# Second-pass edge loads merged from per-pair slots into per-group columns and stored products, with new slot semaphore counts

A Trainium2 kernel in raw Bass, reviewed for correctness before it was run.

## The reference

~~~python
import numpy as np
import jax
import jax.numpy as jnp
def _softmax(x, axis=-1):
    return jax.nn.softmax(x, axis=axis)
def _gelu(x):
    return jax.nn.gelu(x, approximate=True)
def _silu(x):
    return jax.nn.silu(x)
def _sigmoid(x):
    return jax.nn.sigmoid(x)
def _layernorm(x, axis=-1, eps=1e-05):
    m = jnp.mean(x, axis=axis, keepdims=True)
    v = jnp.var(x, axis=axis, keepdims=True)
    return (x - m) / jnp.sqrt(v + eps)
def _scatter_add(tgt, idx, src, axis=0):
    return tgt.at[idx].add(src)
def _segment_sum(src, seg, n):
    return jax.ops.segment_sum(src, seg, n)
kernel_name = 'mk_gnn_resnorm_d2_gnn_r8_8e4340'
def setup_inputs(seed: int=0):
    np.random.seed(seed)
    _w = jnp.asarray
    def _rec_inputs():
        import jax
        import jax.numpy as jnp
        _gk = jax.random.key(seed)
        x = -0.0003713 + 1 * jax.random.normal(jax.random.fold_in(_gk, 1), (6250, 256), jnp.float32)
        _s = jax.random.randint(jax.random.fold_in(_gk, 2), (50000,), 0, 6250, jnp.int32)
        _d = jax.random.randint(jax.random.fold_in(_gk, 3), (50000,), 0, 6250, jnp.int32)
        _loop = jnp.arange(6250, dtype=jnp.int32)
        src = jnp.concatenate([_s, _d, _loop])
        dst = jnp.concatenate([_d, _s, _loop])
        _o = jnp.argsort(dst, stable=True)
        src = src[_o]
        dst = dst[_o]
        edge_attr_256 = 5.93493e-05 + 1.00006 * jax.random.normal(jax.random.fold_in(_gk, 11), (106250, 256), jnp.float32)
        return (x, src, dst, edge_attr_256)
    x, src, dst, edge_attr_256 = _rec_inputs()
    def _L0_gnn_setup():
        import jax, jax.numpy as jnp
        import numpy as np
        N, E, D = (6250, 37500, 256)
        BN_EPS = 1e-05
        def _bn(z, gamma, beta, mean, var):
            return (z - mean) * jax.lax.rsqrt(var + BN_EPS) * gamma + beta
        key = jax.random.key(seed)
        ks = jax.random.split(key, 8)
        s = 1.0 / np.sqrt(D)
        return {'x': jax.random.normal(ks[0], (N, D), dtype=jnp.float32), 'edge_index': jax.random.randint(ks[1], (2, E), 0, N, dtype=jnp.int64), 'edge_attr': jax.random.normal(ks[2], (E, D), dtype=jnp.float32), 'W1': jax.random.normal(ks[3], (D, D), dtype=jnp.float32) * s, 'b1': jnp.zeros((D,), jnp.float32), 'W2': jax.random.normal(ks[4], (D, D), dtype=jnp.float32) * s, 'b2': jnp.zeros((D,), jnp.float32), 'bn1_gamma': jnp.ones((D,), jnp.float32), 'bn1_beta': jnp.zeros((D,), jnp.float32), 'bn1_mean': jnp.zeros((D,), jnp.float32), 'bn1_var': jnp.ones((D,), jnp.float32), 'bn2_gamma': jnp.ones((D,), jnp.float32), 'bn2_beta': jnp.zeros((D,), jnp.float32), 'bn2_mean': jnp.zeros((D,), jnp.float32), 'bn2_var': jnp.ones((D,), jnp.float32)}
    _L0_gnn_all = _L0_gnn_setup()
    _L0_gnn_in = {k: v for k, v in _L0_gnn_all.items() if k in ('W1', 'b1', 'W2', 'b2', 'bn1_gamma', 'bn1_beta', 'bn1_mean', 'bn1_var', 'bn2_gamma', 'bn2_beta', 'bn2_mean', 'bn2_var')}
    del _L0_gnn_all
    def _L1_gnn_setup():
        import jax, jax.numpy as jnp
        import numpy as np
        N, E, D = (2500, 40000, 256)
        EPS = 1e-05
        def _layer_norm(x, gamma, beta):
            mu = jnp.mean(x, axis=-1, keepdims=True)
            var = jnp.mean(jnp.square(x - mu), axis=-1, keepdims=True)
            return (x - mu) * jax.lax.rsqrt(var + EPS) * gamma + beta
        key = jax.random.key(seed)
        ks = jax.random.split(key, 12)
        s = 1.0 / np.sqrt(D)
        s2 = 1.0 / np.sqrt(2 * D)
        return {'node_embeddings': jax.random.normal(ks[0], (N, D), jnp.float32), 'edge_index': jax.random.randint(ks[1], (2, E), 0, N, jnp.int64), 'edge_embeddings': jax.random.normal(ks[2], (E, D), jnp.float32), 'W1m': jax.random.uniform(ks[3], (D, D), jnp.float32, -s, s), 'b1m': jnp.zeros((D,), jnp.float32), 'W2m': jax.random.uniform(ks[4], (D, D), jnp.float32, -s, s), 'b2m': jnp.zeros((D,), jnp.float32), 'W1u': jax.random.uniform(ks[5], (D, 2 * D), jnp.float32, -s, s), 'b1u': jnp.zeros((2 * D,), jnp.float32), 'W2u': jax.random.uniform(ks[6], (2 * D, D), jnp.float32, -s2, s2), 'b2u': jnp.zeros((D,), jnp.float32), 'gamma': jnp.ones((D,), jnp.float32), 'beta': jnp.zeros((D,), jnp.float32)}
    _L1_gnn_all = _L1_gnn_setup()
    _L1_gnn_in = {k: v for k, v in _L1_gnn_all.items() if k in ('W1m', 'b1m', 'W2m', 'b2m', 'W1u', 'b1u', 'W2u', 'b2u', 'gamma', 'beta')}
    del _L1_gnn_all
    return {'x': x, 'src': src, 'dst': dst, 'edge_attr_256': edge_attr_256, 'L0_gnn_W1': _L0_gnn_in['W1'], 'L0_gnn_b1': _L0_gnn_in['b1'], 'L0_gnn_W2': _L0_gnn_in['W2'], 'L0_gnn_b2': _L0_gnn_in['b2'], 'L0_gnn_bn1_gamma': _L0_gnn_in['bn1_gamma'], 'L0_gnn_bn1_beta': _L0_gnn_in['bn1_beta'], 'L0_gnn_bn1_mean': _L0_gnn_in['bn1_mean'], 'L0_gnn_bn1_var': _L0_gnn_in['bn1_var'], 'L0_gnn_bn2_gamma': _L0_gnn_in['bn2_gamma'], 'L0_gnn_bn2_beta': _L0_gnn_in['bn2_beta'], 'L0_gnn_bn2_mean': _L0_gnn_in['bn2_mean'], 'L0_gnn_bn2_var': _L0_gnn_in['bn2_var'], 'L1_gnn_W1m': _L1_gnn_in['W1m'], 'L1_gnn_b1m': _L1_gnn_in['b1m'], 'L1_gnn_W2m': _L1_gnn_in['W2m'], 'L1_gnn_b2m': _L1_gnn_in['b2m'], 'L1_gnn_W1u': _L1_gnn_in['W1u'], 'L1_gnn_b1u': _L1_gnn_in['b1u'], 'L1_gnn_W2u': _L1_gnn_in['W2u'], 'L1_gnn_b2u': _L1_gnn_in['b2u'], 'L1_gnn_gamma': _L1_gnn_in['gamma'], 'L1_gnn_beta': _L1_gnn_in['beta']}
def reference(x, src, dst, edge_attr_256, L0_gnn_W1, L0_gnn_b1, L0_gnn_W2, L0_gnn_b2, L0_gnn_bn1_gamma, L0_gnn_bn1_beta, L0_gnn_bn1_mean, L0_gnn_bn1_var, L0_gnn_bn2_gamma, L0_gnn_bn2_beta, L0_gnn_bn2_mean, L0_gnn_bn2_var, L1_gnn_W1m, L1_gnn_b1m, L1_gnn_W2m, L1_gnn_b2m, L1_gnn_W1u, L1_gnn_b1u, L1_gnn_W2u, L1_gnn_b2u, L1_gnn_gamma, L1_gnn_beta):
    import jax
    import jax.numpy as jnp
    def _L0_gnn_ref(x, edge_index, edge_attr, W1, b1, W2, b2, bn1_gamma, bn1_beta, bn1_mean, bn1_var, bn2_gamma, bn2_beta, bn2_mean, bn2_var):
        import jax, jax.numpy as jnp
        import numpy as np
        N, E, D = (6250, 37500, 256)
        BN_EPS = 1e-05
        def _bn(z, gamma, beta, mean, var):
            return (z - mean) * jax.lax.rsqrt(var + BN_EPS) * gamma + beta
        src, dst = (edge_index[0], edge_index[1])
        msg = jax.nn.relu(x[src] + edge_attr)
        agg = jax.ops.segment_sum(msg, dst, num_segments=x.shape[0])
        conv_out = x + agg
        h = x + conv_out
        f = _bn(h, bn1_gamma, bn1_beta, bn1_mean, bn1_var)
        f = jax.nn.gelu(f @ W1.T + b1, approximate=False)
        f = f @ W2.T + b2
        return _bn(h + f, bn2_gamma, bn2_beta, bn2_mean, bn2_var)
    def _L1_gnn_ref(node_embeddings, edge_index, edge_embeddings, W1m, b1m, W2m, b2m, W1u, b1u, W2u, b2u, gamma, beta):
        import jax, jax.numpy as jnp
        import numpy as np
        N, E, D = (2500, 40000, 256)
        EPS = 1e-05
        def _layer_norm(x, gamma, beta):
            mu = jnp.mean(x, axis=-1, keepdims=True)
            var = jnp.mean(jnp.square(x - mu), axis=-1, keepdims=True)
            return (x - mu) * jax.lax.rsqrt(var + EPS) * gamma + beta
        src = edge_index[0]
        dst = edge_index[1]
        n = node_embeddings.shape[0]
        h = node_embeddings[src] + edge_embeddings
        h = jax.nn.gelu(h @ W1m + b1m, approximate=False)
        messages = h @ W2m + b2m
        agg = jax.ops.segment_sum(messages, dst, num_segments=n)
        deg = jax.ops.segment_sum(jnp.ones((dst.shape[0], 1), node_embeddings.dtype), dst, num_segments=n)
        agg = agg / jnp.maximum(deg, 1.0)
        u = jax.nn.gelu(agg @ W1u + b1u, approximate=False) @ W2u + b2u
        return _layer_norm(node_embeddings + u, gamma, beta)
    edge_index = jnp.stack([src, dst])
    x = _layernorm(x + _L0_gnn_ref(x, edge_index, edge_attr_256, L0_gnn_W1, L0_gnn_b1, L0_gnn_W2, L0_gnn_b2, L0_gnn_bn1_gamma, L0_gnn_bn1_beta, L0_gnn_bn1_mean, L0_gnn_bn1_var, L0_gnn_bn2_gamma, L0_gnn_bn2_beta, L0_gnn_bn2_mean, L0_gnn_bn2_var), axis=-1)
    x = _layernorm(x + _L1_gnn_ref(x, edge_index, edge_attr_256, L1_gnn_W1m, L1_gnn_b1m, L1_gnn_W2m, L1_gnn_b2m, L1_gnn_W1u, L1_gnn_b1u, L1_gnn_W2u, L1_gnn_b2u, L1_gnn_gamma, L1_gnn_beta), axis=-1)
    return x
_drawn_inputs = setup_inputs
def setup_inputs(seed=0):
    import zlib
    import numpy as np
    out = dict(_drawn_inputs(seed))
    spreads = {'L0_gnn_b1': (0.0, 0.8),
     'L0_gnn_b2': (0.0, 0.633),
     'L0_gnn_bn1_gamma': (1.0, 0.2),
     'L0_gnn_bn1_beta': (0.0, 0.8),
     'L0_gnn_bn1_mean': (0.0, 0.8),
     'L0_gnn_bn1_var': (1.0, 0.2),
     'L0_gnn_bn2_gamma': (1.0, 0.2),
     'L0_gnn_bn2_beta': (0.0, 0.789),
     'L0_gnn_bn2_mean': (0.0, 0.692),
     'L0_gnn_bn2_var': (1.0, 0.2),
     'L1_gnn_b1m': (0.0, 0.8),
     'L1_gnn_b2m': (0.0, 0.8),
     'L1_gnn_b1u': (0.0, 0.531),
     'L1_gnn_b2u': (0.0, 0.304),
     'L1_gnn_gamma': (1.0, 0.2),
     'L1_gnn_beta': (0.0, 0.1)}
    factors = {'L1_gnn_W1m': 4.119, 'L1_gnn_W2m': 2.903, 'L1_gnn_W1u': 2.812}
    for name, (base, spread) in spreads.items():
        noise = np.random.default_rng([zlib.crc32(name.encode()), seed]).standard_normal(out[name].shape)
        drawn = base * np.exp(spread * noise) if base else spread * noise
        out[name] = jnp.asarray(drawn.astype(out[name].dtype))
    for name, factor in factors.items():
        out[name] = (out[name] * factor).astype(out[name].dtype)
    return out
~~~

## The kernel before

This version passed the check below.

Parts that the change does not touch are left out, as marked.

~~~python
from collections import namedtuple
from contextlib import ExitStack
import numpy as np
import concourse.bass as bass
from concourse import mybir
ALU = mybir.AluOpType
ACT = mybir.ActivationFunctionType
AX_X = mybir.AxisListType.X
F32 = mybir.dt.float32
F32R = mybir.dt.float32r
I32 = mybir.dt.int32
P = 128
D = 256
KD = D // P
TILES = 8
PAIRS = TILES // 2
GROUP = TILES * P
WIN = 80
CHUNK = 242
BLK = 2
ROUND = 16
PER_ROUND = ROUND // PAIRS
ERING = 8
AHEAD = 3
ZBANKS = 4
EPS = 1e-5
OUTSIDE = -1.0e6
RSQRT_GUESS = 1597463007.0
VT = ["L0_b1", "L0_b2", "bn1_gamma", "bn1_beta", "bn1_mean", "bn1_var",
      "bn2_gamma", "bn2_beta", "bn2_mean", "bn2_var", "b2m", "b2u", "b1u_lo", "b1u_hi"]
VR = ["b1m", "gamma", "beta"]
A_AT, B_AT = 24, 30
STAGES_A = dict(xt=-10, xc=1, h=0, hx=2, z1=1, d0=1, d1=2, d1b=3, d1c=4, d2=5, g=3, z2=4, u=7, uT=8, y0=8, y1=9, st=10, dev0=11, dev1=12,
                x1=13, yr=14, xa=15, xb=16, y=16, xab=18)
STAGES_B = dict(xa=0, xb=8, over=-1, q=0, v0=3, g0=4, v1=7, g=8, w0=11, w1=12, r=13, dev0=16, dev1=17, t=20, t1=21, s=22, s1=23, ss=24,
                o=33, out=35)
DEV_A, DEV_B = 19, 17
ENDING = 80
NO = -10 ** 6
LAST_A = dict(
# ... lines 41 to 48 left out
LAST_B = dict(
# ... lines 50 to 55 left out
LAST_SUMS = 7
COPIES = (None, -16, -14, -11, -6, -3, 3)
TURNS = (-16, -14, -12, -8, -3, 0, 10)
ADDITIONS = (-16, -14, -12, -10, -5, -2, 2)
EARLY = 2
MADE_EARLY = tuple(range(3, 31, 4))
LAST_PAIRS = (0, 2, 4, 5)
ROOTS = ((-2, 0), (-1, 0), (-2, 1), (0, 0), (-1, 1), (1, 0), (0, 1), (1, 1))
# ... lines 64 to 84 left out
def build(nc, x, xT, src, dst, edge, edgeT, w1T, w2T, w1m, w2mT, w1u, w2u, vt, vr, out):
    N = x.shape[0]
    E = edge.shape[0]
    full = E // GROUP
    G = -(-E // GROUP)
    M = G * PAIRS
    repeated = G * GROUP - E
    NW = -(-N // WIN)
    NPAD = N + WIN
    R = N // CHUNK
    ROUNDS = R + 1
    left = N - R * CHUNK
    C = R + 2
    H2 = w1u.shape[1]
    KH = H2 // P
    TURN = 512 - (KD + 1) * WIN
# ... lines 101 to 104 left out
    LOOP_A, LOOP_B = (3, ROUNDS - 1), (4, ROUNDS - 1)
    A_END, B_END = M + max(LAST_A["degrees"]), M + max(n for places in LAST_B.values() for n in places if n is not None)
    LAST = C - 5
    def due(stage, at, stages, last, i, s):
        places = last.get(stage, (None,) * 5)
        found = []
        if stage in stages:
            q, r = divmod(at + stages[stage], ROUND)
            if r == s and (not known(i) or 0 <= i - q < LAST or LAST <= i - q < R and places[i - q - LAST] is None):
                found = [i - q]
        return found + [LAST + e for e, n in enumerate(places) if known(i) and n is not None and M + n == i * ROUND + s]
    def due_a(stage, i, s):
        return due(stage, A_AT, STAGES_A, LAST_A, i, s)
    def due_b(stage, i, s):
        return due(stage, B_AT, STAGES_B, LAST_B, i, s)
    def last_group(places, i, s):
        found = [G - LAST_SUMS + e for e, n in enumerate(places) if known(i) and n is not None and M + n == i * ROUND + s]
        return divmod(found[0], PER_ROUND) if found else None
    def ending(c):
# ... lines 124 to 131 left out
        return chunks[c] if known(c) else (c * CHUNK, CHUNK)
    def nodes(c):
        n0, w = span(c)
        return slice(n0, n0 + w) if known(c) else bass.ds(n0, w)
    def groups_needed(c):
        return need[c] if known(c) else PER_ROUND * c + PER_ROUND + 1
    def degrees_last(c):
        return known(c) and c == R - 1
    def later(c):
        return not known(c) or 0 < c < R
    y_dram = nc.dram_tensor("y_scratch", [N, D], F32, kind="Internal").ap()
    xa_dram = nc.dram_tensor("xa_scratch", [N, D], F32, kind="Internal").ap()
    xb_dram = nc.dram_tensor("xb_scratch", [N, D], F32, kind="Internal").ap()
    z_early = nc.dram_tensor("z_early_scratch", [len(MADE_EARLY), P, 2 * D], F32, kind="Internal").ap()
    z_dram = nc.dram_tensor("z_scratch", [G, P, AHEAD * D], F32, kind="Internal").ap()
    with ExitStack() as ctx:
        def sb(name, shape, dt=F32):
            return ctx.enter_context(nc.sbuf_tensor(name, shape, dt))
        def sem(name):
            return ctx.enter_context(nc.semaphore(name))
        def sems(name, n):
            return [sem(f"{name}{i}") for i in range(n)]
        bank = [ctx.enter_context(nc.psum_tensor(f"bank{i}", [P, 512], F32)) for i in range(8)]
        acc = sb("acc", [P, KD + 1, NPAD])
        e_all = sb("e_all", [P, ERING, 2 * D])
        e_sb = [e_all[:, s, :].rearrange("p (t d) -> p t d", d=D) for s in range(ERING)]
        eT_sb = [e_all[:, s, 0:KD * (2 * P if s % PAIRS < 2 else P)].rearrange("p (k e) -> p k e", k=KD)
                 for s in range(ERING)]
        m_all = sb("m_all", [P, ROUND, 2, D + 4])
        m_sb = [m_all[:, s, :, 0:D] for s in range(ROUND)]
        with ExitStack() as first:
            def sb_first(name, shape):
                return first.enter_context(nc.sbuf_tensor(name, shape, F32))
            ez_sb = [sb_first(f"ez{s}", [P, KD, AHEAD * P]) for s in range(2)]
            zc_sb = [sb_first(f"zc{s}", [P, AHEAD * D]) for s in range(2)]
            w1T_sb, w2T_sb = sb_first("w1T_sb", [P, KD, D]), sb_first("w2T_sb", [P, KD, D])
        m_hi, m_lo = ([sb(f"{n}{j}", [P, 2 * D], F32R) for j in range(ZBANKS)] for n in ("m_hi", "m_lo"))
        src_p, src_u = sb("src_p", [P, TILES, G], I32), sb("src_u", [P, TILES, G], I32)
        rel_p, rel_u = sb("rel_p", [P, TILES, G]), sb("rel_u", [P, TILES, G])
        src_0 = sb("src_0", [P, 2, TILES], I32)
        sel = [sb(f"sel{s}", [P, TILES, P], F32R) for s in range(2)]
        sum_n = [sb(f"sum_n{s}", [WIN, D + 1]) for s in range(2)]
        win_i = sb("win_i", [1, G], I32)
        win_bc = sb("win_bc", [P, G])
        iota_i = sb("iota_i", [P, WIN], I32)
        iota = sb("iota", [P, WIN])
        place = sb("place", [P, 1], I32)
        repeat, win_col = sb("repeat", [P, 1]), sb("win_col", [P, 1])
        extent = sb("extent", [P, 4])
        general = sb("general", [P, 1], I32)
        rel_k = sb("rel_k", [P, TILES])
        zero = sb("zero", [P, 1])
        eps, root = sb("eps", [P, 2 * BLK]), sb("root", [P, 2 * BLK])
        ones = sb("ones", [P, P])
# ... lines 186 to 267 left out
        bn_made, acc_zero, w_fused, w_kept = map(sem, ("bn_made", "acc_zero", "w_fused", "w_kept"))
        e_in, m_in = sems("e_in", ERING), sems("m_in", ROUND)
        ez_in, z_out = sems("ez_in", 2), sems("z_out", 2)
        early_in, early_made, early_kept, early_out, early_summed = (
            sems("early_in", 2), sem("early_made"), sem("early_kept"), sem("early_out"), sem("early_summed"))
        z_kept0, z_kept, z_put = map(sem, ("z_kept0", "z_kept", "z_put"))
        e_moved = sem("e_moved")
        last_in, half_added, half_made = map(sem, ("last_in", "half_added", "half_made"))
        added, act_made, act_high, act_low, z_made = map(sem, ("added", "act_made", "act_high", "act_low", "z_made"))
        sel_made, pair_summed, sum_copied, sum_turned, acc_done = map(
            sem, ("sel_made", "pair_summed", "sum_copied", "sum_turned", "acc_done"))
# ... lines 279 to 302 left out
        def edge_rows(n):
            g, j = divmod(n, PAIRS)
            rows = edge[first_edge(g):first_edge(g) + GROUP, :].rearrange("(p u) d -> p u d", u=TILES)
            return rows[:, 2 * j:2 * j + 2, :]
        def edge_columns(g, first, last):
            e0 = first_edge(g)
            return edgeT[:, e0 + first * P:e0 + last * P].rearrange("(k p) e -> p k e", p=P)
        def nodes_T(array, c):
            n0, w = chunks[c]
            return array.rearrange("(k p) n -> p k n", p=P)[:, :, n0:n0 + w]
        def node_rows(array, c):
            n0, w = chunks[c]
            return array[n0:n0 + w, :].rearrange("(b p) d -> p b d", b=rows_of(c)[1])
        ends_by_psum = PER_ROUND * (ROUNDS - 1)
        def by_sbuf(i, q):
            return PER_ROUND * i + q < 1 or ends_by_psum <= PER_ROUND * i + q < G
        def z_bank(s):
            return bank[4 + s % ZBANKS]
        def e_bank(s):
            return bank[4 + s % 2]
        ahead_bank = bank[6:8]
        def node_bank(c, i):
            if known(c) and c == R + 1 and not i:
                return bank[(G - 2) % 2]
            return bank[(4 + 2 * (c - R) if ending(c) else 2) + i]
        def shifted(c, k, w):
            return tiles_a(c).xc[:, k, 0:w] if ending(c) else node_bank(c, 1)[:, k * CHUNK:k * CHUNK + w]
        def v_bank(c, half):
            return bank[4 + 2 * (c - R) + half if ending(c) else 3]
        def w_bank(c):
            return v_bank(c, 0)
        def e_used(i, s):
            return 16 * (2 * i + s // ERING + 1)
        def e_used_again(i, s):
            each = 32 if s % PAIRS == 2 else 16
            return each * (2 * i) + each * (s // ERING + 1) + 16 * (M // ERING)
        def turned_already(g):
            return known(g) and g >= G - 2
        def last_pair(i, s):
            return known(i) and ROUND * i + s == M - 1
        def m_used(i):
            return 32 * i + 32
        def m_used_again(i):
            return 32 * i + 32 + 32 * (M // ROUND)
        def whole_message(i, s):
            return known(i) and ROUND * i + s >= M - PAIRS
        def early(i, s):
            return known(i) and ROUND * i + s >= M - EARLY * PAIRS
        def early_tiles(k):
            g, j = (G - 1, 3) if k == 3 * EARLY else (G - EARLY + k // 3, k % 3)
            first = 2 * j + tile_of(*divmod(PAIRS * g + j, ROUND))
            return g, first, 2 * j + (1 if j == 2 and g < G - 1 else 2)
        def early_at(i, s):
            return [k for k, n in enumerate(MADE_EARLY) if known(i) and ROUND * i + s == n]
        early_e = [node[:, 6 + a, :].rearrange("p (k e) -> p k e", k=KD) for a in range(2)]
        early_z = node[:, 8, :]
        def tile_of(i, s):
            return 1 if known(i) and ROUND * i + s == M - PAIRS else 0
        def ez_used(i, q):
            return 32 * i + 16 * (q // 2 + 1)
        @block.sync
        def _(sp):
            sp.dma_start(src_0[:], src[0:2 * GROUP].rearrange("(g p u) -> p g u", p=P, u=TILES)).then_inc(src_first, 16)
            sp.dma_start(vt_sb[:], vt).then_inc(vt_in, 16)
            for n in range(ERING):
                sp.dma_start(e_sb[n], edge_rows(n)).then_inc(e_in[n], 16)
                if n == 1:
                    sp.dma_start(w1m_sb[:], w1m.rearrange("(k p) m -> p k m", p=P)).then_inc(w1m_in, 16)
                if n in (1, 5):
                    g = n // PAIRS
                    sp.dma_start(ez_sb[g][:], edge_columns(g, TILES - AHEAD, TILES)).then_inc(ez_in[g], 16)
            for tile, array in ((w2mT_sb, w2mT), (w1u_sb, w1u), (w1T_sb, w1T), (w2T_sb, w2T)):
                sp.dma_start(tile[:], array.rearrange("(k p) m -> p k m", p=P)).then_inc(consts_in, 16)
            sp.dma_start(b2u_row[:], vt[:, VT.index("b2u"):VT.index("b2u") + 1, :].rearrange("p a k -> a k p"),
                         allow_slow_non_contiguous=True).then_inc(consts_in, 16)
            sp.dma_start(vr_sb[:, 0:len(VR), :], vr.partition_broadcast(P)).then_inc(consts_in, 16)
            def load_again(n, early=False):
                g, j = divmod(n, PAIRS)
                slot = n % ERING
                k = 3 * (g - G + EARLY) + j
                if early and g == G - 1 and j >= 2:
                    sp.wait_ge(early_out, 16 * len(MADE_EARLY))
                    for half in ((0, D), (D, 2 * D)) if j == 2 else ((0, 2 * D),):
                        sp.dma_start(e_all[:, slot, slice(*half)], z_early[k, :, slice(*half)]).then_inc(e_in[slot], 16)
                    return
                if j < 3 and early and k >= 0:
                    first, last = early_tiles(k)[1:]
                    sp.wait_ge(early_out, 16 * len(MADE_EARLY))
                    sp.dma_start(e_all[:, slot, (first - 2 * j) * D:(last - 2 * j) * D],
                                 z_early[k, :, (first - 2 * j) * D:(last - 2 * j) * D]).then_inc(e_in[slot], 16)
                elif j < 3:
                    sp.dma_start(eT_sb[slot], edge_columns(g, 2 * j, 2 * j + (2 if j < 2 else 1))).then_inc(e_in[slot], 16)
                if j == 2:
                    sp.wait_ge(z_out[g % 2], 16 * (g // 2 + 1))
                    sp.dma_start(e_all[:, slot, D:2 * D], z_dram[g, :, 0:D]).then_inc(e_in[slot], 16)
                if j == 3:
                    sp.dma_start(e_all[:, slot, :], z_dram[g, :, D:3 * D]).then_inc(e_in[slot], 16)
            def store_ahead(g):
                sp.wait_ge(z_kept0, g + 1)
                sp.wait_ge(z_kept, g + 1)
                sp.dma_start(z_dram[g], zc_sb[g % 2][:]).then_inc(z_out[g % 2], 16)
            def edges_first(n, early=False):
                g, j = divmod(n, PAIRS)
                if n == 2 * ROUND:
                    sp.wait_ge(w_kept, KD + 2)
                    sp.dma_start(bmu[1:2, :].bitcast(F32), bmu_lo[:].bitcast(F32)).then_inc(bias_in, 16)
                if n + ERING < M:
                    sp.wait_ge(e_moved, n + 1)
                    sp.dma_start(e_sb[n % ERING], edge_rows(n + ERING)).then_inc(e_in[n % ERING], 16)
                if j == 0 and 1 <= g < G - (2 if early else 1):
                    sp.wait_ge(pair_summed, PAIRS * g)
                    sp.dma_start(ez_sb[(g + 1) % 2][:], edge_columns(g + 1, TILES - AHEAD, TILES)
                                 ).then_inc(ez_in[(g + 1) % 2], 16)
                if j == 3 and 1 <= g < G:
                    store_ahead(g - 1)
            def edges_second(n, early=False):
                g, j = divmod(n, PAIRS)
                if n + ERING < M:
                    if j < 3:
                        sp.wait_ge(z_made, 3 * g + j + 1)
                    if j >= 2:
                        sp.wait_ge(z_put, 2 * g + j - 1)
                    load_again(n + ERING, early)
            def node_a(i, s):
                if (i, s) == (0, ROUND - 1):
                    sp.dma_start(xt_x, xT.rearrange("(k p) n -> p k n", p=P)[:, :, R * CHUNK:N]).then_inc(xt_x_in, 16)
                for c in due_a("xt", i, s):
                    if c:
                        sp.wait_ge(a_h, c)
                        sp.wait_ge(a_xc, c)
                    else:
                        sp.wait_ge(lists_turned, 4)
                    sp.dma_start(xt_n[:], nodes_T(xT, c)).then_inc(xt_in, 16)
                for c in due_a("xab", i, s):
                    rows, t = rows_of(c)[0], tiles_a(c)
                    sp.wait_ge(a_xab, 2 * (c + 1))
                    sp.dma_start(node_rows(xa_dram, c), t.xa[0:rows, :, :]).then_inc(xab_out, 16)
                    sp.dma_start(node_rows(xb_dram, c), t.xb[0:rows, :, :]).then_inc(xab_out, 16)
                for c in due_a("y", i, s):
                    sp.wait_ge(a_yr, c + 1)
                    sp.dma_start(node_rows(y_dram, c), tiles_a(c).y[0:rows_of(c)[0], :, :]).then_inc(y_out, 16)
            def node_b(i, s):
                for c in due_b("xa", i, s):
                    rows, t = rows_of(c)[0], tiles_b(c)
                    if ending(c):
                        sp.wait_ge(added, 2 * M - PAIRS)
                    elif c and not apart_b(c):
                        sp.wait_ge(b_r, c)
                    elif not c:
                        sp.wait_ge(xab_out, 32 * C)
                        sp.wait_ge(y_out, 16 * C)
# ... lines 454 to 469 left out
            def early_columns(n):
                for k in [0, 1] * (n == 0) + [k + 2 for k, at in enumerate(MADE_EARLY[:-2]) if at + 2 == n]:
# ... lines 472 to 474 left out
                    else:
                        sp.wait_ge(early_made, k - 1)
                    sp.dma_start(early_e[k % 2][:, :, 0:(last - first) * P], edge_columns(g, first, last)
                                 ).then_inc(early_in[k % 2], 16)
                for k, at in enumerate(MADE_EARLY):
# ... lines 480 to 482 left out
            def prefill():
                sp.wait_ge(e_moved, M)
                for n in range(ERING):
                    load_again(n)
            def load_weights():
                sp.wait_ge(a_h, C)
# ... lines 489 to 517 left out
        def _(pool):
# ... lines 519 to 564 left out
            for k, (c, second) in enumerate(roots):
# ... lines 566 to 570 left out
                if c == R - 2 and second:
                    pool.wait_ge(b_o, c)
                elif c == R - 2:
                    pool.wait_ge(b_dev, DEV_B * (R - 2))
                    pool.wait_ge(b_o, c - 1)
# ... lines 576 to 578 left out
        def _(act):
# ... lines 580 to 602 left out
            def node_a(i, s):
                for c in due_a("xc", i, s):
# ... lines 605 to 610 left out
                    if later(c):
                        act.wait_ge(a_xab, 2 * c)
                    elif not ending(c):
                        act.wait_ge(w_kept, KD + 3)
                    for k in range(KD):
# ... lines 616 to 663 left out
            def move_edges(i, s):
                act.wait_ge(e_in[s % ERING], e_used(i, s))
                if not (known(i) and ROUND * i + s < 2):
                    act.wait_ge(added, ROUND * i + s - 1)
                act.copy(e_bank(s)[:], e_all[:, s % ERING, :]).then_inc(e_moved, 1)
            def relu(i, s):
                if last_pair(i, s):
                    act.wait_ge(half_added, 1)
                    act.activation(m_sb[s][:, 0:1, :], m_sb[s][:, 0:1, :], ACT.Relu).then_inc(half_made, 1)
                    act.wait_ge(added, M)
                    act.activation(m_sb[s][:, 1:2, :], m_sb[s][:, 1:2, :], ACT.Relu).then_inc(act_made, 1)
                    return
                act.wait_ge(added, ROUND * i + s + 1)
                act.activation(m_sb[s], m_sb[s], ACT.Relu).then_inc(act_made, 1)
            def keep_two(i, q):
                act.wait_ge(pair_summed, PAIRS * (PER_ROUND * i + q) + 2)
                if not (known(i) and PER_ROUND * i + q < 2):
                    act.wait_ge(z_out[q % 2], 32 * i + 16 * (q // 2))
                act.copy(zc_sb[q % 2][:, 0:2 * D], ahead_bank[0][:]).then_inc(z_kept0, 1)
            def keep_third(i, q):
                act.wait_ge(pair_summed, PAIRS * (PER_ROUND * i + q) + PAIRS)
                act.copy(zc_sb[q % 2][:, 2 * D:3 * D], ahead_bank[1][:, 0:D]).then_inc(z_kept, 1)
            def keep_early(k):
                act.wait_ge(early_made, k + 1)
                if k:
                    act.wait_ge(early_out, 16 * k)
                act.copy(early_z, bank[3][:]).then_inc(early_kept, 1)
            def put_z(i, s, taken):
                act.wait_ge(e_in[s % ERING], e_used_again(i, s))
                if not (known(i) and ROUND * i + s < ZBANKS):
                    act.wait_ge(taken, ROUND * i + s - ZBANKS + 1)
                lo = D if s % PAIRS == 2 and not (taken is act_low and early(i, s)) else tile_of(i, s) * D
                if s % PAIRS == 2 and lo:
                    act.wait_ge(z_made, 3 * (PER_ROUND * i + s // PAIRS) + 3)
                act.copy(z_bank(s)[:, lo:2 * D], e_all[:, s % ERING, lo:2 * D]).then_inc(z_put, 1)
            def gelu(i, s):
                if last_pair(i, s):
                    act.wait_ge(pair_summed, 2 * M - ZBANKS)
                    act.wait_ge(half_added, 2)
                    act.activation(m_sb[s][:, 0:1, :], m_sb[s][:, 0:1, :], ACT.Gelu).then_inc(half_made, 1)
                    act.wait_ge(added, 2 * M)
                    act.activation(m_sb[s][:, 1:2, :], m_sb[s][:, 1:2, :], ACT.Gelu).then_inc(act_made, 1)
                    return
                act.wait_ge(added, M + ROUND * i + s + 1)
                if early(i, s) and s % PAIRS < 3:
                    act.wait_ge(early_summed, (ROUND * i + s - M) // PAIRS * 3 + 3 * EARLY + s % PAIRS + 1)
                if s % PAIRS == 3 and not (known(i) and ROUND * i + s < ZBANKS):
                    act.wait_ge(pair_summed, M + ROUND * i + s - ZBANKS + 1)
                z, hi = (a[:, tile_of(i, s) * D:2 * D] for a in (z_bank(s), m_hi[s % ZBANKS]))
                if whole_message(i, s):
                    t = tile_of(i, s)
                    act.activation(m_sb[s][:, t:2, :], z.rearrange("p (t d) -> p t d", d=D), ACT.Gelu).then_inc(act_made, 1)
                    return
                act.activation(hi, z, ACT.Gelu).then_inc(act_high, 1)
                act.activation(z, z, ACT.Gelu).then_inc(act_made, 1)
# ... lines 719 to 743 left out
            def second_pass(i, s):
                q, j = divmod(s, PAIRS)
                if not known(i) or i * ROUND + s < M:
                    if j == 1 and not early(i, s):
                        put_z(i, s + 1, act_low)
                    gelu(i, s)
                    if j == 1 and not early(i, s):
                        put_z(i, s + 2, act_low)
                    ahead = divmod(ROUND * i + s + 2, ROUND) if known(i) else (i, s)
                    if early(*ahead) and ROUND * i + s + 2 < M:
                        put_z(*ahead, act_low)
                for k in early_at(i, s - 1):
                    keep_early(k)
# ... lines 757 to 790 left out
        def _(pe):
            def turn_ends(i, by_place, to):
                rows = ends_f[i].rearrange("g (p u) -> g u p" if by_place else "g (u p) -> g u p", u=TILES)
                for u in range(TILES):
                    last = pe.transpose(bank[to + u // 4][:, u % 4 * G:(u % 4 + 1) * G], rows[:, u, :], ident[0:G, 0:G])
                last.then_inc(lists_turned, 1)
# ... lines 797 to 839 left out
            def node_a(i, s):
                for c in due_a("z1", i, s):
                    pe.wait_ge(a_h, c + 1)
                    if ending(c):
                        if c == R:
                            pe.wait_ge(added, M - 1)
                        else:
                            pe.wait_ge(acc_done, G - 1)
                    elif later(c):
                        pe.wait_ge(a_yr, c)
                    else:
# ... lines 851 to 911 left out
            def turn_sums(psum, sums, degrees):
# ... lines 913 to 918 left out
                return last
            def tile_sums(psum, selection, slot, u):
                return pe.matmul(psum[:, 0:D + 1], selection[:, u, :].bitcast(F32), m_all[:, slot, u % 2, 0:D + 1],
                                 start=(u == 0), stop=(u == TILES - 1), skip_group_check=True)
            def tile_sums_turned(psum, selection, slot, u):
                for k in range(KD + 1):
                    values = m_all[:, slot, u % 2, k * P:(k + 1) * P] if k < KD else ones[:]
                    last = pe.matmul(psum[:, TURN + k * WIN:TURN + (k + 1) * WIN], values, selection[:, u, 0:WIN].bitcast(F32),
                                     start=(u == 0), stop=(u == TILES - 1), skip_group_check=True)
                return last
            def sum_all_windows(h, q):
                pe.sem_inc(gen_go, 1)
                with pe.Fori(0, NW) as k:
                    n = h * NW + k
                    pe.wait_ge(gen_sel, n + 1)
                    pe.wait_ge(gen_acc, n + 1)
                    for u in range(TILES):
                        last = tile_sums(bank[0], sel[0], PAIRS * q + u // 2, u)
                    last.then_inc(gen_seg, 1)
# ... lines 938 to 951 left out
            def sums(i, s):
                q, j = divmod(s, PAIRS)
                g = PER_ROUND * i + q
                if last_pair(i, s):
                    pe.wait_ge(half_made, 1)
                    tile_sums_turned(bank[q % 2], sel[q % 2], s, TILES - 2)
                    pe.wait_ge(act_made, M)
                    return tile_sums_turned(bank[q % 2], sel[q % 2], s, TILES - 1)
                pe.wait_ge(act_made, ROUND * i + s + 1)
                if j % 2 == 0:
                    pe.wait_ge(sel_made, 2 * g + j // 2 + 1)
                if j == 0:
                    if not (known(g) and g < 2):
                        pe.wait_ge(acc_done, g - 1)
                for u in (2 * j, 2 * j + 1):
                    last = (tile_sums_turned if turned_already(g) else tile_sums)(bank[q % 2], sel[q % 2], s, u)
                return last
            def turn_group(first, i, q):
                h = first + PER_ROUND * i + q
                pe.wait_ge(sum_copied, h + 1 - (2 if first else 0))
                if first:
                    pe.wait_ge(acc_done, h)
                    pe.wait_ge(iota_put, 1)
                    pe.wait_ge(sel_made, 2 * (min(h + 3, G + ends_by_psum) if known(h) else h + 3))
                return turn_sums(bank[2 if first else q % 2], sum_n[q % 2], first == 0)
            def product(i, s, taken):
                pe.wait_ge(e_in[s % ERING], e_used_again(i, s))
                if not (known(i) and ROUND * i + s < ZBANKS):
                    pe.wait_ge(taken, ROUND * i + s - ZBANKS + 1)
                for t in range(tile_of(i, s), 2 if s % PAIRS < 2 else 1):
                    for k in range(KD):
                        last = pe.matmul(z_bank(s)[:, t * D:(t + 1) * D], eT_sb[s % ERING][:, k, t * P:(t + 1) * P],
                                         w1m_sb[:, k, :], start=(k == 0), stop=(k == KD - 1))
                last.then_inc(z_made, 1)
            def make_early(k):
                pe.wait_ge(early_in[k % 2], 16 * (k // 2 + 1))
                if k:
                    pe.wait_ge(early_kept, k)
                g, first, last = early_tiles(k)
                for t in range(first, last):
                    for f in range(KD):
                        done = pe.matmul(bank[3][:, t % 2 * D:(t % 2 + 1) * D], early_e[k % 2][:, f, (t - first) * P:(t - first + 1) * P],
                                         w1m_sb[:, f, :], start=(f == 0), stop=(f == KD - 1))
                done.then_inc(early_made, 1)
            def sums_split(i, s):
                q, j = divmod(s, PAIRS)
                h = G + PER_ROUND * i + q
                if last_pair(i, s):
                    pe.wait_ge(half_made, 2)
                elif whole_message(i, s):
                    pe.wait_ge(act_made, M + ROUND * i + s + 1)
                else:
                    pe.wait_ge(act_low, ROUND * i + s + 1)
                if j % 2 == 0:
                    pe.wait_ge(sel_made, 2 * h + j // 2 + 1)
                if j == 0:
                    if known(h) and h < G + 2:
                        pe.wait_ge(acc_done, G)
                    else:
                        pe.wait_ge(sum_copied, h - 3)
                for t in range(tile_of(i, s), 2):
# ... lines 1013 to 1015 left out
                    if whole_message(i, s):
                        last = pe.matmul(bank[q % 2][:, 0:D], sel[q % 2][:, u, :].bitcast(F32),
                                         m_sb[s][:, t, :],
                                         start=(u == 1), stop=(u == TILES - 1), skip_group_check=True)
                        continue
                    for part in (m_lo, m_hi):
                        last = pe.matmul(bank[q % 2][:, 0:D], sel[q % 2][:, u, :], part[s % ZBANKS][:, t * D:(t + 1) * D],
                                         start=(u == 2 * j + tile_of(i, s) and j == 0 and part is m_lo), stop=(u == TILES - 1 and part is m_hi),
                                         skip_group_check=True)
                if j == 3:
                    last.then_inc(pair_summed, PAIRS)
                elif early(i, s + PAIRS) and not early(i, s + PAIRS - EARLY * PAIRS):
                    last.then_inc(early_summed, 1)
            def first_pass(i, s):
                q, j = divmod(s, PAIRS)
                before = (i, q - 1) if q else (i - 1, PER_ROUND - 1)
                if not known(i) or i * ROUND + s < M:
                    a = None if known(i) and PER_ROUND * i + q == G - 1 else (0, 1, None, 2)[j]
                    if a is not None:
                        ahead(i, q, a)
                    last = sums(i, s)
# ... lines 1037 to 1048 left out
            def second_pass(i, s):
# ... lines 1050 to 1053 left out
                for e, n in enumerate(LAST_PAIRS):
                    if known(i) and M + n == i * ROUND + s:
                        sums_split(*divmod(M - PAIRS + e, ROUND))
                if j < 3 and (not known(i) or i * ROUND + s < M) and not early(i, s):
                    product(i, s, act_low)
                for k in early_at(i, s):
                    make_early(k)
# ... lines 1061 to 1066 left out
            def sums_general(i, q):
                for a in range(AHEAD):
                    ahead(i, q, a)
                pe.wait_ge(act_made, ROUND * i + PAIRS * (q + 1))
# ... lines 1071 to 1097 left out
        def _(dve):
# ... lines 1099 to 1219 left out
            def accumulate_group(first, i, q, rows):
# ... lines 1221 to 1223 left out
                if known(g) and first == 0 and turned_already(g):
                    dve.wait_ge(pair_summed, PAIRS * (g + 1))
                elif known(g) and first and g >= G - LAST_SUMS:
                    dve.wait_ge(sum_turned, 1 + g - (G - LAST_SUMS))
                elif first:
                    dve.wait_ge(z_made, 3 * (g + 3) + 2)
                else:
                    dve.wait_ge(pair_summed, PAIRS * (g + 1) + 2)
# ... lines 1232 to 1234 left out
            def all_windows(rel, first, i, q, rows):
# ... lines 1236 to 1239 left out
                dve.tensor_tensor(rel_k[:], rel[:, :, bass.ds(g, 1)].rearrange("p u a -> p (u a)"),
                                  win_bc[:, bass.ds(g, 1)].broadcast_to([P, TILES]), ALU.add).then_inc(gen_rel, 1)
                with dve.Fori(0, NW) as k:
                    n = h * NW + k
                    dve.wait_ge(gen_rel, h * (NW + 1) + k + 1)
                    select(0, rel_k[:].unsqueeze(2), 0, TILES).then_inc(gen_sel, 1)
                    dve.wait_ge(gen_sel, n + 1)
                    dve.tensor_scalar(rel_k[:], rel_k[:], float(-WIN), None, ALU.add).then_inc(gen_rel, 1)
# ... lines 1248 to 1264 left out
            def add_rows(i, s, in_place, done):
                q, j = divmod(s, PAIRS)
                g = PER_ROUND * i + q
                if in_place and early(i, s):
                    dve.wait_ge(z_put, 2 * (G - EARLY) + ROUND * i + s - (M - EARLY * PAIRS) + 1)
                elif j < 3:
                    dve.wait_ge(z_made, 3 * g + j + 1)
                if j >= 2 and not (in_place and early(i, s)):
                    dve.wait_ge(z_put, 2 * g + j - 1)
                if last_pair(i, s):
                    z = z_bank(s)[:].rearrange("p (t d) -> p t d", d=D)
                    dve.wait_ge(last_in, 32)
                    dve.tensor_tensor(m_sb[s][:, 0, :], z[:, 0, :], m_sb[s][:, 0, :], ALU.add
# ... lines 1278 to 1282 left out
                dve.wait_ge(m_in[s], m_used_again(i) - 16 * tile_of(i, s) - (16 if s == ROUND - 1 else 0))
                z, m = z_bank(s)[:].rearrange("p (t d) -> p t d", d=D)[:, tile_of(i, s):2, :], m_sb[s][:, tile_of(i, s):2, :]
                dve.tensor_tensor(z if in_place else m, z, m, ALU.add).then_inc(done, 1)
            def low_part(i, s):
                dve.wait_ge(act_high, ROUND * i + s + 1)
                dve.wait_ge(act_made, M + ROUND * i + s + 1)
                lo, z, hi = (a[:, tile_of(i, s) * D:2 * D] for a in (m_lo[s % ZBANKS], z_bank(s), m_hi[s % ZBANKS]))
                dve.tensor_tensor(lo, z, hi.bitcast(F32), ALU.subtract).then_inc(act_low, 1)
            def statistics(m, values, rows, blocks, at=0):
                for b in range(blocks):
# ... lines 1293 to 1420 left out
            def node_b(i, s):
# ... lines 1422 to 1473 left out
                for b, c in [(b, c) for b, stage in enumerate(("s", "s1")) for c in due_b(stage, i, s)]:
                    (rows, blocks), t = rows_of(c), tiles_b(c)
                    if b:
                        pass
                    elif apart_b(c):
                        dve.wait_ge(xb_x_in[c - R + 1], 16)
                    else:
# ... lines 1481 to 1585 left out
def kernel(**inputs):
# ... lines 1587 to 1602 left out
    args = {k: nc.dram_tensor(f"in_{k}", v.shape, mybir.dt.from_np(v.dtype), kind="ExternalInput").ap()
            for k, v in arrays.items()}
    out = nc.dram_tensor("out", list(a["x"].shape), F32, kind="ExternalOutput").ap()
# ... lines 1606 to 1609 left out
~~~

## The change

The second pass used to load transposed edge columns pair by pair and the stored early products in two pieces. The change treats four ring slots as one 2048-element group buffer. One DMA brings the 640 transposed columns of the five tiles still to be multiplied, and one brings the 768 stored products of the other three. Fewer and larger DMAs result, and the waits on `e_in` are recounted for the ordinary groups and for the last two groups, whose products are made early.

~~~diff
--- before.py
+++ after.py
@@ -154,10 +154,12 @@
         bank = [ctx.enter_context(nc.psum_tensor(f"bank{i}", [P, 512], F32)) for i in range(8)]
         acc = sb("acc", [P, KD + 1, NPAD])
         e_all = sb("e_all", [P, ERING, 2 * D])
         e_sb = [e_all[:, s, :].rearrange("p (t d) -> p t d", d=D) for s in range(ERING)]
-        eT_sb = [e_all[:, s, 0:KD * (2 * P if s % PAIRS < 2 else P)].rearrange("p (k e) -> p k e", k=KD)
-                 for s in range(ERING)]
+        made_columns = (TILES - AHEAD) * P
+        group_slots = [e_all[:, a * PAIRS:(a + 1) * PAIRS, :].rearrange("p s n -> p (s n)") for a in range(2)]
+        eT_sb = [a[:, 0:KD * made_columns].rearrange("p (k e) -> p k e", k=KD) for a in group_slots]
+        ahead_sb = [a[:, KD * made_columns:PAIRS * 2 * D] for a in group_slots]
         m_all = sb("m_all", [P, ROUND, 2, D + 4])
         m_sb = [m_all[:, s, :, 0:D] for s in range(ROUND)]
         with ExitStack() as first:
             def sb_first(name, shape):
@@ -332,11 +334,16 @@
         def w_bank(c):
             return v_bank(c, 0)
         def e_used(i, s):
             return 16 * (2 * i + s // ERING + 1)
-        def e_used_again(i, s):
-            each = 32 if s % PAIRS == 2 else 16
-            return each * (2 * i) + each * (s // ERING + 1) + 16 * (M // ERING)
+        def columns_used(i, s):
+            return 16 * (2 * i + s // ERING + 1) + 16 * (M // ERING)
+        def ahead_used(i, s):
+            return 16 * (2 * i + s // ERING + 1) + 16 * (M // ERING)
+        def early_used(i, s):
+            if s % PAIRS in (1, 2):
+                return 16 * (s % PAIRS) + (16 * (M // ERING) if s % PAIRS == 1 else 16 * (M // ERING))
+            return columns_used(i, s) if s % PAIRS == 0 else ahead_used(i, s)
         def turned_already(g):
             return known(g) and g >= G - 2
         def last_pair(i, s):
             return known(i) and ROUND * i + s == M - 1
@@ -389,15 +396,13 @@
                     first, last = early_tiles(k)[1:]
                     sp.wait_ge(early_out, 16 * len(MADE_EARLY))
                     sp.dma_start(e_all[:, slot, (first - 2 * j) * D:(last - 2 * j) * D],
                                  z_early[k, :, (first - 2 * j) * D:(last - 2 * j) * D]).then_inc(e_in[slot], 16)
-                elif j < 3:
-                    sp.dma_start(eT_sb[slot], edge_columns(g, 2 * j, 2 * j + (2 if j < 2 else 1))).then_inc(e_in[slot], 16)
-                if j == 2:
+                elif j == 0:
+                    sp.dma_start(eT_sb[g % 2], edge_columns(g, 0, TILES - AHEAD)).then_inc(e_in[slot], 16)
+                if j == 3:
                     sp.wait_ge(z_out[g % 2], 16 * (g // 2 + 1))
-                    sp.dma_start(e_all[:, slot, D:2 * D], z_dram[g, :, 0:D]).then_inc(e_in[slot], 16)
-                if j == 3:
-                    sp.dma_start(e_all[:, slot, :], z_dram[g, :, D:3 * D]).then_inc(e_in[slot], 16)
+                    sp.dma_start(ahead_sb[g % 2], z_dram[g]).then_inc(e_in[slot], 16)
             def store_ahead(g):
                 sp.wait_ge(z_kept0, g + 1)
                 sp.wait_ge(z_kept, g + 1)
                 sp.dma_start(z_dram[g], zc_sb[g % 2][:]).then_inc(z_out[g % 2], 16)
@@ -416,13 +421,15 @@
                 if j == 3 and 1 <= g < G:
                     store_ahead(g - 1)
             def edges_second(n, early=False):
                 g, j = divmod(n, PAIRS)
-                if n + ERING < M:
-                    if j < 3:
-                        sp.wait_ge(z_made, 3 * g + j + 1)
-                    if j >= 2:
-                        sp.wait_ge(z_put, 2 * g + j - 1)
+                if n + ERING < M and j == 2:
+                    sp.wait_ge(z_made, 3 * g + 3)
+                    sp.wait_ge(z_put, 2 * g + 1)
+                    for a in range(3):
+                        load_again(n - j + a + ERING, early)
+                if n + ERING < M and j == 3:
+                    sp.wait_ge(z_put, 2 * g + 2)
                     load_again(n + ERING, early)
             def node_a(i, s):
                 if (i, s) == (0, ROUND - 1):
                     sp.dma_start(xt_x, xT.rearrange("(k p) n -> p k n", p=P)[:, :, R * CHUNK:N]).then_inc(xt_x_in, 16)
@@ -688,9 +695,14 @@
                 if k:
                     act.wait_ge(early_out, 16 * k)
                 act.copy(early_z, bank[3][:]).then_inc(early_kept, 1)
             def put_z(i, s, taken):
-                act.wait_ge(e_in[s % ERING], e_used_again(i, s))
+                if taken is act_low and early(i, s):
+                    act.wait_ge(e_in[s % ERING], early_used(i, s))
+                    if s % PAIRS == 2 and ROUND * i + s < M - PAIRS:
+                        act.wait_ge(e_in[s % ERING + 1], ahead_used(i, s))
+                else:
+                    act.wait_ge(e_in[s % ERING // PAIRS * PAIRS + 3], ahead_used(i, s))
                 if not (known(i) and ROUND * i + s < ZBANKS):
                     act.wait_ge(taken, ROUND * i + s - ZBANKS + 1)
                 lo = D if s % PAIRS == 2 and not (taken is act_low and early(i, s)) else tile_of(i, s) * D
                 if s % PAIRS == 2 and lo:
@@ -974,14 +986,14 @@
                     pe.wait_ge(iota_put, 1)
                     pe.wait_ge(sel_made, 2 * (min(h + 3, G + ends_by_psum) if known(h) else h + 3))
                 return turn_sums(bank[2 if first else q % 2], sum_n[q % 2], first == 0)
             def product(i, s, taken):
-                pe.wait_ge(e_in[s % ERING], e_used_again(i, s))
+                pe.wait_ge(e_in[s % ERING // PAIRS * PAIRS], columns_used(i, s))
                 if not (known(i) and ROUND * i + s < ZBANKS):
                     pe.wait_ge(taken, ROUND * i + s - ZBANKS + 1)
                 for t in range(tile_of(i, s), 2 if s % PAIRS < 2 else 1):
                     for k in range(KD):
-                        last = pe.matmul(z_bank(s)[:, t * D:(t + 1) * D], eT_sb[s % ERING][:, k, t * P:(t + 1) * P],
+                        last = pe.matmul(z_bank(s)[:, t * D:(t + 1) * D], eT_sb[s % ERING // PAIRS][:, k, (s % PAIRS * 2 + t) * P:(s % PAIRS * 2 + t + 1) * P],
                                          w1m_sb[:, k, :], start=(k == 0), stop=(k == KD - 1))
                 last.then_inc(z_made, 1)
             def make_early(k):
                 pe.wait_ge(early_in[k % 2], 16 * (k // 2 + 1))
~~~

## The check

The check is the build for the chip, then a run in the instruction-level simulator with its race detector on. The run must end, and the outputs must be finite and agree with the reference within bounds. The ways it can end:

A. it passes
B. a data race: two accesses to the same memory (SBUF, PSUM or DRAM) that nothing orders, a PSUM bank conflict among them
C. a semaphore race: a wait that different increments can meet, or an increment or clear that is not ordered with a wait and can change what the wait sees
D. deadlock or hang: instructions wait on each other for ever, whether the build finds the cycle, the simulator stops, or the run times out
E. NaN or inf turns up in an output or on the way
F. wrong values: finite, but they differ from the reference by more than the check allows
G. a read of memory that was never written or still holds another tile's data, or an access out of bounds
H. the build refuses the kernel: no space, an operand or instruction that the hardware rules do not allow, or a check of the builder such as low-precision accumulation
I. the chip stops the program with an error

## The review, before the run

Sizes used: E = 106250 gives G = 104, M = 416 and M // ERING = 52. Every `e_in` slot ends the first pass at 52 × 16 = 832. `early` is true from n = 408, so it covers groups 102 (slots 0–3) and 103 (slots 4–7).

**Layout.** `KD*made_columns` is 1280, and 2048 − 1280 = 768 = AHEAD·D, which matches `z_dram[g]`. `put_z` still reads `e_all[:, s % ERING, lo:2 * D]`. For pair 2 with lo = D this is group offset 1280, and for pair 3 it is 1536, so both fall inside `ahead_sb` in the right order. `product` indexes tile `s % PAIRS * 2 + t`, which runs over 0–4, inside 640 columns. Safe.

**Reuse of the column area.** The load for group g+2 waits on `z_made` ≥ 3g+3, so all three products of g have read it. It also waits on `z_put` ≥ 2g+1, which protects the second half of slot 6 when group 103 overwrites it whole. Safe.

**Reuse of the product area.** The load is issued at j = 3 after `sp.wait_ge(z_put, 2 * g + 2)`, by which time both copies of group g are done. The DRAM side is ordered by the `z_out` wait, which moved with the load. Safe.

**Prefill.** It runs after `e_moved` ≥ M, so no first-pass copy still reads the ring. Safe.

**Ordinary counts.** Slots 0 and 4 get one 16 per group for columns, and slots 3 and 7 one 16 per group for products. `columns_used` and `ahead_used` give 832 + 16·(n//8 + 1), which matches each trip. `s % ERING // PAIRS * PAIRS` evaluates left to right to 0 or 4. The general path never uses `early_used` and is consistent.

**Early counts.** Slots 1 and 2 (and 5 and 6) now receive no second-pass increment until group 102 or 103.
- n = 408: slot 0 has 51 column loads plus one early load, 1664. The wait is 1664.
- n = 409: slot 1 has 832 + 16 = 848. `early_used` gives 16·1 + 832 = 848.
- n = 410: `load_again(410, True)` has g = 102, so the `g == G - 1` branch with two halves is not taken. The `k >= 0` branch issues one DMA for tile 4, and the old second DMA into this slot, `z_dram[g, :, 0:D]`, is gone. Slot 2 ends at 848. `early_used` returns `16 * (s % PAIRS)` + 832 = 864.
- n = 411: slot 3 reaches 1664. The wait is 1664.
- n = 412 and 413: 1664 and 848, both met.
- n = 414: two halves give 864, and the wait is 864.
- n = 415: 1664, met.

The n = 410 entry cannot be met. The old formula took 32 per trip, and slot 2 then did receive two DMAs for group 102. The new code moved one of them to `e_in[3]` and added the matching wait, `act.wait_ge(e_in[s % ERING + 1], ahead_used(i, s))`. The slot's own target stayed at 32, which is right only for group 103. Both arms of the conditional in `early_used` are the same, so nothing corrects it.

**Consequence.** ScalarE calls `put_z` for 410 from `second_pass` at n = 408, after that step's `gelu`. It stops there on `e_in[2]` ≥ 864 with the semaphore at 848. `z_put` then never reaches 207, which VectorE's `add_rows` for n = 410 needs, and the remaining sums and node stages wait behind it. No later increment of `e_in[2]` exists, because n + ERING < M has run out for that slot.

**Is this path taken?** A group of 1024 sorted edges at an average degree of 17 covers about 60 nodes, below WIN = 80. The windowed path with early products should therefore run on these inputs.

Numerics and operand shapes are unchanged: the same matmuls run on the same values. No unordered access was found before the stall.

Least trusted place: `early_used` for pair 2 of group G − 2.

A 4%, B 2%, C 1%, D 90%, E 0.5%, F 1%, G 0.5%, H 1%, I 0%.

Forecast: D

## The result

The version deadlocked.

~~~text
DeadlockException: Deadlock detected!
simulate(): machine quiescent with 27 timeline(s) still parked — deadlock:
  core 0 I-10598: parked on SemWait { wait: SyncWait { sync_type: semaphore, id: 227, ant_name: Some("last_dev1"), wait_mode: sem_ge_imm, wait_value: Some(2), wait_reg: None }, receive_overhead_ns: 35 }
  core 0 I-10600: parked on DeviceAcquire { device: Engine { engine: Pool, component: WAIT_STAGE }, role: OTHER, parts: DeviceParts { mask: 65535, mode: 0 } }
  core 0 I-10602: parked on DeviceAcquire { device: Engine { engine: Pool, component: WAIT_STAGE }, role: OTHER, parts: DeviceParts { mask: 65535, mode: 0 } }
  core 0 I-12722: parked on SemWait { wait: SyncWait { sync_type: semaphore, id: 123, ant_name: Some("e_in2"), wait_mode: sem_ge_imm, wait_value: Some(864), wait_reg: None }, receive_overhead_ns: 4 }
  core 0 I-16011: parked on DeviceAcquire { device: Engine { engine: PE, component: WAIT_STAGE }, role: OTHER, parts: DeviceParts { mask: 65535, mode: 0 } }
  core 0 I-16011: parked on SemWait { wait: SyncWait { sync_type: semaphore, id: 206, ant_name: Some("b_g0"), wait_mode: sem_ge_imm, wait_value: Some(25), wait_reg: None }, receive_overhead_ns: 29 }
  core 0 I-16012: parked on DeviceAcquire { device: Engine { engine: PE, component: WAIT_STAGE }, role: OTHER, parts: DeviceParts { mask: 65535, mode: 0 } }
  core 0 I-16013: parked on DeviceAcquire { device: Engine { engine: PE, component: WAIT_STAGE }, role: OTHER, parts: DeviceParts { mask: 65535, mode: 0 } }
  core 0 I-16014: parked on DeviceAcquire { device: Engine { engine: PE, component: WAIT_STAGE }, role: OTHER, parts: DeviceParts { mask: 65535, mode: 0 } }
  core 0 I-16015: parked on DeviceAcquire { device: Engine { engine: PE, component: WAIT_STAGE }, role: OTHER, parts: DeviceParts { mask: 65535, mode: 0 } }
  core 0 I-16016: parked on DeviceAcquire { device: Engine { engine: PE, component: WAIT_STAGE }, role: OTHER, parts: DeviceParts { mask: 65535, mode: 0 } }
  core 0 I-16019: parked on DeviceAcquire { device: Engine { engine: PE, component: WAIT_STAGE }, role: OTHER, parts: DeviceParts { mask: 65535, mode: 0 } }
  core 0 I-21103: parked on SemWait { wait: SyncWait { sync_type: semaphore, id: 157, ant_name: Some("z_put"), wait_mode: sem_ge_imm, wait_value: Some(207), wait_reg: None }, receive_overhead_ns: 11 }
  core 0 I-4753: parked on SemWait { wait: SyncWait { sync_type: semaphore, id: 162, ant_name: Some("added"), wait_mode: sem_ge_imm, wait_value: Some(828), wait_reg: None }, receive_overhead_ns: 0 }
[cut]
~~~

## The repair

A later version passed the same check. Against the failing version:

~~~diff
--- before.py
+++ after.py
@@ -335,19 +335,19 @@
             return v_bank(c, 0)
         def e_used(i, s):
             return 16 * (2 * i + s // ERING + 1)
         def columns_used(i, s):
             return 16 * (2 * i + s // ERING + 1) + 16 * (M // ERING)
         def ahead_used(i, s):
             return 16 * (2 * i + s // ERING + 1) + 16 * (M // ERING)
         def early_used(i, s):
             if s % PAIRS in (1, 2):
-                return 16 * (s % PAIRS) + (16 * (M // ERING) if s % PAIRS == 1 else 16 * (M // ERING))
+                return (32 if ROUND * i + s == M - PAIRS + 2 else 16) + (16 * (M // ERING) if s % PAIRS == 1 else 16 * (M // ERING))
             return columns_used(i, s) if s % PAIRS == 0 else ahead_used(i, s)
         def turned_already(g):
             return known(g) and g >= G - 2
         def last_pair(i, s):
             return known(i) and ROUND * i + s == M - 1
         def m_used(i):
             return 32 * i + 32
         def m_used_again(i):
             return 32 * i + 32 + 32 * (M // ROUND)
~~~

## Why

The fault is the slot target that `early_used` returns for pair 410. That pair is the third of group 102, the first of the two groups whose products are made early.

N and E give G = 104 and M = 416. Every `e_in` semaphore leaves the first pass at 16 × 52 = 832.

**Increments on `e_in[2]` in the second pass.** The new `load_again` handles an ordinary group with only `elif j == 0:` (columns) and `if j == 3:` (products). A third pair therefore posts nothing on slot 2. The exception is group 102, where k = 2 satisfies `if j < 3 and early and k >= 0:` and one DMA is issued. The two-half branch needs `g == G - 1`, so it belongs to pair 414 on slot 6. `e_in[2]` ends at 832 + 16 = 848.

**The wait.** For `s % PAIRS` equal to 2 the code returns `16 * (s % PAIRS)` plus 832, which is 864. In the code shown, only this call asks for 864 on `e_in2`. In the first pass `e_used` would need round 26, and rounds with edges stop at 25. `product` now waits only on slots 0 and 4.

**Code order.**
- SyncE issues the load of pair 410 in `edges_second(402)`. Slot 2 gets no load after it, because 410 + ERING exceeds M.
- ScalarE reaches `put_z` of pair 410 in `second_pass` at n = 408, after that trip's `gelu`. By then `z_put` is 204 + 2 = 206.
- VectorE's `add_rows` for pair 410 waits for 2·102 + 2 + 1 = 207.

ScalarE waits for an increment that no instruction holds. VectorE waits for ScalarE. The tool prints both: `e_in2` with `wait_value: Some(864)` and `z_put` with `wait_value: Some(207)`. The wait on `added` at 828 equals `2 * M - PAIRS` in SyncE's `node_b` for an ending chunk. That count needs pair 411 added, so it follows from the stall.

So this is not a cycle of waits. It is one unreachable count with a queue of dependants behind it.

**The repair.** Its one changed line asks for 32 only when `ROUND * i + s == M - PAIRS + 2`, which is pair 414, and for 16 otherwise. Pair 410 then waits for 848. Pairs 409 and 413 still wait for 848, and pair 414 still waits for 864.

This cures the fault, because 848 is the full count of the DMA that brings tile 4. The other half of pair 410's copy lies in the product area. It is covered by `act.wait_ge(e_in[s % ERING + 1], ahead_used(i, s))`, which asks for 1664 on `e_in[3]`, exactly what that slot receives. The wait is lowered without exposing unloaded bytes.

The regrouped views, the new `edges_second` and the new indices in `product` stay as they were, and the later version passed with them. The conditional with two equal arms also stays, and has no effect.

**Not settled.** The value of `e_in2` at the stop is not printed, so 848 is a count from the code. The list is cut, and the lines that raise `last_dev1` and `b_g0` are left out. Those two waits fit as consequences but cannot be traced here.

## On a chip

On a chip the kernel would hang too, since no instruction ever brings `e_in[2]` to 864 and every later ScalarE instruction stands behind that wait. This rests on the count in the code and on the Trainium skill's "Debugging Trainium Hangs", which lists unsatisfiable semaphore waits as a cause of hangs; a chip run is not shown.

## The review in hindsight

The review was right in both letter and cause. The deciding step was to go through each of the last eight pairs and check the slot's count against the target. At n = 410 it wrote "Slot 2 ends at 848. `early_used` returns `16 * (s % PAIRS)` + 832 = 864."

It got the 848 by following `load_again(410, True)` through its branches. It did not assume that pair 2 behaves alike in both early groups. It also explained the leftover: one of the two DMAs of the old scheme had moved to `e_in[3]`, while the slot's own target stayed at 32.

It carried the stall forward to `z_put` at 207, and the tool printed that value. It also gave the reason why no later increment of the slot exists.

No real flaw shows in the parts that decided the outcome. The review did not say where SyncE would park, but that wait comes after the load that matters and does not alter the conclusion.

## What to carry to other kernels

When DMAs are merged or moved to another slot's semaphore, recount each semaphore from the issuing branches, separately for every special trip at the end of the loop. A formula keyed only on the position within a group, such as `s % PAIRS`, can be wrong when two groups send a different number of DMAs to that position. A wait one DMA too high stops its engine for good when nothing later can raise that semaphore, and waits on other engines then appear in the report as consequences; look for the one whose count nothing can still raise.
